# Transformer layer with layer norm, causal rotary attention and gated feed-forward

A Trainium2 kernel in raw Bass, and a series of changes to it. Each change is traced through the code, then its result is given.

The kernel runs one layer on four batches of 512 tokens, each batch in four groups of four heads; `body(b)` walks 14 positions per group, once before the loop, twice inside `Fori` and once after it. The tensor engine interleaves scores for the next group's row maxima, transposed scores, the product with the values, and the output projection and feed-forward of the preceding batch. The vector engine takes row maxima, norms and residual sums, the scalar engine exponentials, tanh and copies out of PSUM, Pool the causal mask, the bf16 splits and the value layout, and SP all DMAs. The banks `m_b[0]` and `m_b[1]` are shared by many steps, and `x2` holds a batch from `add_x` to `store`. Hand-written semaphore counts alone order the engines.

## The inputs

The reference program's inputs, by name, type and shape:

~~~text
L0_attn_X: float32 [4, 512, 128]
L0_attn_W_q: float32 [128, 128]
L0_attn_W_k: float32 [128, 128]
L0_attn_W_v: float32 [128, 128]
L0_attn_W_o: float32 [128, 128]
L0_ffn_w_gate: int32 [384, 128]
L0_ffn_w_up: int32 [384, 128]
L0_ffn_w_down: int32 [128, 384]
~~~

## The kernel

This version passes the check below.

~~~python
from contextlib import ExitStack
import concourse.bass as bass
from concourse import mybir
B, T, D = 4, 512, 128
H, DH = 16, 8
P = 128
NB = T // P
HID = 384
NC = HID // P
UH = 4
G = H // UH
EPS = 1e-5
SCALE = float(DH) ** -0.5
W_SCALE = 1.0 / 127.0
MASKED = -1e30
Q_PART = [0, 0, 0, 1, 1, 2]
K_PART = [0, 1, 2, 0, 1, 0]
TERMS = len(Q_PART)
XR = TERMS * DH
MR = 3
NAT = [(3, a, 1) for a in range(4)] + [(2, a, 1) for a in range(4)] + [(1, 0, 2), (1, 2, 2), (0, 0, 4)]
STS = ([[(a, 0, 0)] for a in range(4)] + [[(a, 1, 0), (a, 3, 384)] for a in range(4)]
       + [[(2 * p, 2, 0), (2 * p + 1, 2, 256)] for p in range(2)])
PLACE = {(a, kb): (n, c) for n, pieces in enumerate(STS) for a, kb, c in pieces}
NN, NS = len(NAT), len(STS)
POS = 14
ST_AT = 4
PV_AT = {3: 0, 5: 1, 7: 3, 9: 2}
def layer_kernel(nc, X_d, WqT, WqsT, WkT, WksT, WvT, WoT, WgT, WuT, WdT, cos_d, sin_d, ident_d, mask_d, out_d):
    F32, BF16, I32 = mybir.dt.float32, mybir.dt.bfloat16, mybir.dt.int32
    ALU, ACT, AX = mybir.AluOpType, mybir.ActivationFunctionType, mybir.AxisListType
    x_v = X_d.rearrange("b (i p) d -> b p i d", p=P)
    out_v = out_d.rearrange("b (i p) d -> b p i d", p=P)
    q_scr = nc.dram_tensor("q_scr", [B, XR + MR, H, T], BF16, kind="Internal").ap()
    k_scr = nc.dram_tensor("k_scr", [B, XR, H, T], BF16, kind="Internal").ap()
    ctx = ExitStack()
    with ctx:
        def sb(name, shape, dt=F32):
            return ctx.enter_context(nc.sbuf_tensor(name, shape, dt))
        def sem(name):
            return ctx.enter_context(nc.semaphore(name))
        def bank(name):
            return ctx.enter_context(nc.psum_tensor(name, [P, T], F32))
        x_sb = sb("x_sb", [P, B * NB, D])
        w_proj = sb("w_proj", [P, 6, D])
        w_int = sb("w_int", [P, 3, HID], I32)
        w_ffn = sb("w_ffn", [P, 3, HID])
        cos, sin = sb("cos", [P, T]), sb("sin", [P, T])
        ident, ident16 = sb("ident", [P, P]), sb("ident16", [P, P], BF16)
        mask, mask16 = sb("mask", [P, P]), sb("mask16", [P, P], BF16)
        minus = sb("minus", [P, T], BF16)
        qx, kx = sb("qx", [P, H, T], BF16), sb("kx", [P, H, T], BF16)
        stats, mean_var, rstd = sb("stats", [P, NB, 6]), sb("mean_var", [P, NB, 2]), sb("rstd", [P, NB])
        stats2, mean_var2, rstd2 = sb("stats2", [P, NB, 6]), sb("mean_var2", [P, NB, 2]), sb("rstd2", [P, NB])
        power = sb("power", [P, NB])
        xn, xnT = sb("xn", [P, NB, D]), sb("xnT", [P, T])
        rot = sb("rot", [P, 4, T])
        rest = sb("rest", [P, 2, T])
        parts = sb("parts", [P, 2, 3, T], BF16)
        v_nat = sb("v_nat", [P, NB, D])
        v_aug = sb("v_aug", [P, NB, H, 32])
        m_row = sb("m_row", [P, UH * NB])
        m_rest = sb("m_rest", [P, UH * NB])
        m_parts = sb("m_parts", [P, 3, UH * NB], BF16)
        mT = sb("mT", [3 * UH * NB, P], BF16)
        pT = sb("pT", [P, 2, NS, T])
        o_sb = sb("o_sb", [P, 2, T])
        denom = sb("denom", [P, NB, 8])
        o_nat, oT = sb("o_nat", [P, NB, D]), sb("oT", [P, T])
        x2, xn2, xn2T = sb("x2", [P, NB, D]), sb("xn2", [P, NB, D]), sb("xn2T", [P, T])
        th, gated = sb("th", [P, T]), sb("gated", [P, T])
        hT = sb("hT", [P, NC, T])
        nat_b = [bank("nat0"), bank("nat1")]
        st_b = [bank("st0"), bank("st1")]
        o_b = [bank("o0"), bank("o1")]
        m_b = [bank("misc0"), bank("misc1")]
        x0_in, x_in, w_in, wi_in = sem("x0_in"), sem("x_in"), sem("w_in"), sem("wi_in")
        c_in, zero_w = sem("c_in"), sem("zero_w")
        ones_in, scr_q, scr_k = sem("ones_in"), sem("scr_q"), sem("scr_k")
        pair_in = [sem("pair0_in"), sem("pair1_in")]
        m_in = [sem("m_in0"), sem("m_in1")]
        stored = sem("stored")
        nat_done, st_done, pv_done, mt_done = sem("nat_done"), sem("st_done"), sem("pv_done"), sem("mt_done")
        xt_done, proj_done, ot_done, ont_done = sem("xt_done"), sem("proj_done"), sem("ot_done"), sem("ont_done")
        wo_done, x2t_done, gu_done, down_done = sem("wo_done"), sem("x2t_done"), sem("gu_done"), sem("down_done")
        max_done, rot_done, const_done = sem("max_done"), sem("rot_done"), sem("const_done")
        ln1, ln2, xn_done, xn2_done = sem("ln1"), sem("ln2"), sem("xn_done"), sem("xn2_done")
        denom_done, onat_done, x2_done = sem("denom_done"), sem("onat_done"), sem("x2_done")
        gated_done, h_done, y_done = sem("gated_done"), sem("h_done"), sem("y_done")
        exp_done, mtc_done, xtc_done, vc_done = sem("exp_done"), sem("mtc_done"), sem("xtc_done"), sem("vc_done")
        oc_done, ontc_done, x2tc_done, tanh_done = sem("oc_done"), sem("ontc_done"), sem("x2tc_done"), sem("tanh_done")
        clear_done, mp, mask_done = sem("clear_done"), sem("mp"), sem("mask_done")
        split, va_done, rs1_done, rs2_done = sem("split"), sem("va_done"), sem("rs1_done"), sem("rs2_done")
        MASKS = 5
        MP, SPLIT = 4, 5
        block = ctx.enter_context(nc.Block())
        @block.tensor
        def _(pe):
            def nat_step(u, g, i):
                j, a0, n = NAT[i]
                w = P * (j + 1)
                out = nat_b[(i + g * NN) % 2]
                pe.wait_ge(max_done, u * NN + i - 1) if not (isinstance(u, int) and u * NN + i < 2) else None
                o3 = out[:, 0:n * w].rearrange("p (a k) -> p a k", a=n)
                pe.matmul(o3[:, :, P * j:w], ident16[:, :],
                          mask16[:, :].unsqueeze(1).broadcast_to([P, n, P]) if n > 1 else mask16[:, :].unsqueeze(1),
                          start=True, stop=False, skip_group_check=True)
                for a in range(n):
                    h = UH * g + a0 + a
                    mm = pe.matmul(o3[:, a, :], qx[:, h, P * j:P * j + P], kx[:, h, 0:w],
                                   start=False, stop=True, skip_group_check=True)
                mm.then_inc(nat_done, 1)
            def st_step(u, b, g, i):
                if i == 0:
                    pe.wait_ge(m_in[g % 2], 16 * (G // 2 * b + g // 2 + 1))
                if not (isinstance(u, int) and u * NS + i < 2):
                    pe.wait_ge(exp_done, u * NS + i - 1)
                for a, kb, c in STS[i]:
                    h = UH * g + a
                    mm = pe.matmul(st_b[i % 2][:, c:c + T - P * kb], kx[:, h, P * kb:P * kb + P],
                                   qx[:, h, P * kb:T], start=True, stop=True)
                mm.then_inc(st_done, 1)
            def pv_step(u, g, kb, b, first):
                need = {0: 1, 1: 3, 3: 3, 2: 5}[kb]
                pe.wait_ge(mask_done, u * MASKS + need)
                if kb == 0 and g == 0:
                    pe.wait_ge(va_done, b + 1)
                if kb == 0 and g % 2 == 0 and not first:
                    pe.wait_ge(oc_done, 2 * b + g // 2 - 1)
                for a in range(UH):
                    n, c = PLACE[a, kb]
                    mm = pe.matmul(o_b[g // 2][32 * a:32 * a + 32, P * kb:T], v_aug[:, kb, UH * g + a, :],
                                   pT[:, g % 2, n, c:c + T - P * kb],
                                   start=(g % 2 == 0 and kb == 0), stop=(g % 2 == 1 and kb == 2),
                                   skip_group_check=True)
                if kb == 2:
                    mm.then_inc(pv_done, 1)
            def max_T(u):
                n = MP * (u + 1) if isinstance(u, int) else pe.to_reg(MP * (u + 1))
                pe.wait_ge(const_done, 1)
                pe.wait_ge(mp, n)
                pe.transpose(m_b[0][0:3 * UH * NB, 0:P // 2].bitcast(BF16),
                             m_parts[:, :, :].rearrange("p c m -> p (c m)"), ident16[:, :]).then_inc(mt_done, 1)
            def four_T(out, src, done):
                for i in range(NB):
                    mm = pe.transpose(out[:, P * i:P * i + P], src(i), ident[:, :])
                mm.then_inc(done, 1)
            def xn_T(b):
                pe.wait_ge(xn_done, b + 1)
                four_T(m_b[1], lambda i: xn[:, i, :], xt_done)
            def project(b, n):
                if n == 0:
                    pe.wait_ge(xtc_done, b + 1)
                if n < 4:
                    pe.matmul(m_b[n % 2][:, :], w_proj[:, n, :], xnT[:, :], start=True, stop=True).then_inc(proj_done, 1)
                else:
                    for i in range(NB):
                        mm = pe.matmul(m_b[0][:, P * i:P * i + P], xnT[:, P * i:P * i + P], w_proj[:, 4, :],
                                       start=True, stop=True)
                    mm.then_inc(proj_done, 1)
            def o_T(b, t):
                pe.wait_ge(oc_done, 2 * b + t + 1)
                four_T(m_b[1], lambda i: o_sb[:, t, P * i:P * i + P], ot_done)
            def on_T(b):
                pe.wait_ge(onat_done, 2 * b + 2)
                four_T(m_b[0], lambda i: o_nat[:, i, :], ont_done)
            def w_o(b):
                pe.wait_ge(ontc_done, b + 1)
                for i in range(NB):
                    mm = pe.matmul(m_b[1][:, P * i:P * i + P], oT[:, P * i:P * i + P], w_proj[:, 5, :],
                                   start=True, stop=True)
                mm.then_inc(wo_done, 1)
            def xn2_T(b):
                pe.wait_ge(xn2_done, b + 1)
                four_T(m_b[1], lambda i: xn2[:, i, :], x2t_done)
            def gate_up(b, c):
                if c == 0:
                    pe.wait_ge(x2tc_done, b + 1)
                else:
                    pe.wait_ge(h_done, NC * b + c)
                for n in range(2):
                    pe.matmul(m_b[n][:, :], w_ffn[:, n, P * c:P * c + P], xn2T[:, :],
                              start=True, stop=True).then_inc(gu_done, 1)
            def down(b):
                pe.wait_ge(h_done, NC * b + NC)
                for i in range(NB):
                    for c in range(NC):
                        mm = pe.matmul(m_b[0][:, P * i:P * i + P], hT[:, c, P * i:P * i + P],
                                       w_ffn[:, 2, P * c:P * c + P], start=(c == 0), stop=(c == NC - 1))
                mm.then_inc(down_done, 1)
            def body(b, first, last):
                for g in range(G):
                    u = b * G + g
                    for p in range(POS):
                        if p < NN and not (last and g == G - 1):
                            ng = (g + 1) % G
                            nb_ = b + 1 if g == G - 1 else b
                            if p == 0 and ng % 2 == 0:
                                pe.wait_ge(pair_in[ng // 2], 32 * (nb_ + 1))
                            nat_step(u + 1, ng, p)
                        if p in PV_AT and not (first and g == 0):
                            pv_step(u - 1, (g - 1) % G, PV_AT[p], b - 1 if g == 0 else b,
                                    first if g else False)
                        if p == 1:
                            if g == 0 and not first:
                                pe.wait_ge(mtc_done, u)
                            if g == 1 and not last:
                                pe.wait_ge(rot_done, 4 * (b + 1) + 3)
                            if g == 1 and last:
                                pe.wait_ge(mtc_done, u)
                            if g == 2 and not last:
                                pe.wait_ge(vc_done, b + 2)
                            if g == 2 and last:
                                pe.wait_ge(ontc_done, b)
                            if g == 3 and not first:
                                pe.wait_ge(h_done, NC * (b - 1) + 2)
                            if g == 3 and first:
                                pe.wait_ge(mtc_done, u)
                            max_T(u)
                        if g == 0 and not last:
                            if p == 3:
                                xn_T(b + 1)
                            if p == 5:
                                pe.wait_ge(mtc_done, u + 1)
                                project(b + 1, 0)
                            if p == 6:
                                project(b + 1, 1)
                            if p == 8:
                                pe.wait_ge(rot_done, 4 * (b + 1) + 1)
                                project(b + 1, 2)
                            if p == 9:
                                pe.wait_ge(rot_done, 4 * (b + 1) + 2)
                                project(b + 1, 3)
                        if g == 0 and not first and p == 12:
                            if last:
                                pe.wait_ge(h_done, NC * (b - 1))
                            else:
                                pe.wait_ge(rot_done, 4 * (b + 1) + 4)
                            o_T(b - 1, 0)
                        if g == 1 and not first:
                            if p == 3:
                                pe.wait_ge(onat_done, 2 * (b - 1) + 1)
                                o_T(b - 1, 1)
                            if p == 6:
                                pe.wait_ge(mtc_done, u + 1)
                                on_T(b - 1)
                            if p == 9:
                                w_o(b - 1)
                        if g == 1 and not last and p == 11:
                            if first:
                                pe.wait_ge(mtc_done, u + 1)
                            else:
                                pe.wait_ge(ontc_done, b)
                            project(b + 1, 4)
                        if g == 2 and not first:
                            if p == 4:
                                xn2_T(b - 1)
                            if p == 6:
                                pe.wait_ge(mtc_done, u + 1)
                                gate_up(b - 1, 0)
                            if p == 10:
                                gate_up(b - 1, 1)
                        if g == 3 and not first:
                            if p == 4:
                                pe.wait_ge(mtc_done, u + 1)
                                gate_up(b - 1, 2)
                            if p == 9:
                                down(b - 1)
                        if p >= ST_AT:
                            st_step(u, b, g, p - ST_AT)
            pe.wait_ge(const_done, 2)
            xn_T(0)
            pe.wait_ge(w_in, 16 * 6)
            project(0, 0)
            project(0, 1)
            pe.wait_ge(rot_done, 1)
            project(0, 2)
            pe.wait_ge(rot_done, 2)
            project(0, 3)
            pe.wait_ge(rot_done, 3)
            project(0, 4)
            pe.wait_ge(ones_in, 32)
            pe.wait_ge(pair_in[0], 32)
            for i in range(NN):
                nat_step(0, 0, i)
            pe.wait_ge(vc_done, 1)
            pe.wait_ge(rot_done, 4)
            pe.wait_ge(const_done, 3)
            body(0, True, False)
            with pe.Fori(1, B - 1) as b:
                body(b, False, False)
            body(B - 1, False, True)
            for kb in (0, 1, 3, 2):
                pv_step(B * G - 1, G - 1, kb, B - 1, False)
            pe.wait_ge(h_done, NC * (B - 1))
            o_T(B - 1, 0)
            pe.wait_ge(onat_done, 2 * B - 1)
            o_T(B - 1, 1)
            pe.wait_ge(y_done, B - 1)
            on_T(B - 1)
            w_o(B - 1)
            xn2_T(B - 1)
            for c in range(NC):
                gate_up(B - 1, c)
            down(B - 1)
        @block.vector
        def _(dve):
            def row_max(u, g, i):
                j, a0, n = NAT[i]
                w = P * (j + 1)
                dve.wait_ge(nat_done, u * NN + i + 1)
                if i == 0 and not (isinstance(u, int) and u == 0):
                    dve.wait_ge(mp, MP * u)
                dve.reduce_max(m_row[:, NB * a0 + j:NB * (a0 + n - 1) + j + 1:NB],
                               nat_b[(i + g * NN) % 2][:, 0:n * w].rearrange("p (a k) -> p a k", a=n),
                               AX.X).then_inc(max_done, 1)
            def moments(b, src, st, mv, step):
                for i in range(NB):
                    last = dve.bn_stats(st[:, i, :], src(i))
                last.then_inc(step, 1)
                n = 2 * b + 1 if isinstance(b, int) else dve.to_reg(2 * b + 1)
                dve.wait_ge(x0_in, 16)
                dve.wait_ge(step, n)
                for i in range(NB):
                    last = dve.bn_aggr(mv[:, i, :], st[:, i, :])
                last.then_inc(step, 1)
            def centre(b, src, mv, rs, dst, rstd_done, done):
                dve.wait_ge(rstd_done, 2 * b + 2)
                for i in range(NB):
                    last = dve.tensor_scalar(dst[:, i, :], src(i), mv[:, i, 0:1], rs[:, i:i + 1],
                                             ALU.subtract, ALU.mult)
                last.then_inc(done, 1)
            xs = x_sb[:, :, :].rearrange("p (b i) d -> p b i d", b=B)
            def moments1(b):
                moments(b, lambda i: xs[:, b, i, :], stats, mean_var, ln1)
            def centre1(b):
                if not (isinstance(b, int) and b == 0):
                    dve.wait_ge(xt_done, b)
                centre(b, lambda i: xs[:, b, i, :], mean_var, rstd, xn, rs1_done, xn_done)
            def moments2(b):
                moments(b, lambda i: x2[:, i, :], stats2, mean_var2, ln2)
            def centre2(b):
                centre(b, lambda i: x2[:, i, :], mean_var2, rstd2, xn2, rs2_done, xn2_done)
            def rotate(b, n):
                dve.wait_ge(proj_done, 5 * b + n + 1)
                if n % 2 == 0 and not (isinstance(b, int) and b == 0):
                    dve.wait_ge(split, SPLIT * (2 * (b - 1) + n // 2) + 1)
                dve.tensor_tensor(rot[:, n, :], m_b[n % 2][:, :], (cos if n % 2 == 0 else sin)[:, :],
                                  ALU.mult).then_inc(rot_done, 1)
            def normalise(b, t):
                dve.wait_ge(ot_done, 2 * b + t + 1)
                o4 = m_b[1][:, :].rearrange("p (i a s e) -> p i a s e", i=NB, a=UH, s=2)
                dn = denom[:, :, :].rearrange("p i (a s) -> p i a s", s=2)
                dve.reciprocal(dn, o4[:, :, :, :, DH]).then_inc(denom_done, 1)
                dve.wait_ge(denom_done, 2 * b + t + 1)
                on = o_nat[:, :, :].rearrange("p i (t s a e) -> p i t s a e", t=2, s=2, a=UH)
                for s in range(2):
                    last = dve.tensor_tensor(on[:, :, t, s, :, :], o4[:, :, :, s, 0:DH],
                                             dn[:, :, :, s].unsqueeze(3).broadcast_to([P, NB, UH, DH]), ALU.mult)
                last.then_inc(onat_done, 1)
            def add_x(b):
                dve.wait_ge(wo_done, b + 1)
                xs = x_sb[:, :, :].rearrange("p (b n) d -> p b (n d)", b=B)
                dve.tensor_tensor(x2[:, :, :].rearrange("p i d -> p (i d)"), m_b[1][:, :], xs[:, b, :],
                                  ALU.add).then_inc(x2_done, 1)
                dve.wait_ge(x2_done, b + 1)
            def hidden(b, c):
                dve.wait_ge(tanh_done, NC * b + c + 1)
                dve.scalar_tensor_tensor(gated[:, :], th[:, :], 1.0, m_b[0][:, :], ALU.add,
                                         ALU.mult).then_inc(gated_done, 1)
                dve.wait_ge(gated_done, NC * b + c + 1)
                dve.wait_ge(gu_done, 2 * (NC * b + c) + 2)
                dve.scalar_tensor_tensor(hT[:, c, :], gated[:, :], 0.5, m_b[1][:, :], ALU.mult,
                                         ALU.mult).then_inc(h_done, 1)
            def add_y(b):
                dve.wait_ge(down_done, b + 1)
                x2f = x2[:, :, :].rearrange("p i d -> p (i d)")
                dve.tensor_tensor(x2f, m_b[0][:, :], x2f, ALU.add).then_inc(y_done, 1)
            def body(b, first, last):
                for g in range(G):
                    u = b * G + g
                    for p in range(POS):
                        if p < NN and not (last and g == G - 1):
                            row_max(u + 1, (g + 1) % G, p)
                        if g == 0 and not last:
                            if p == 0:
                                moments1(b + 1)
                            if p == 2:
                                centre1(b + 1)
                            if p in (5, 6, 8, 9):
                                rotate(b + 1, (5, 6, 8, 9).index(p))
                        if g == 0 and p == 12 and not first:
                            normalise(b - 1, 0)
                        if g == 1 and not first:
                            if p == 3:
                                normalise(b - 1, 1)
                            if p == 9:
                                add_x(b - 1)
                                moments2(b - 1)
                        if g == 2 and not first and p == 3:
                            centre2(b - 1)
                        if g == 2 and not first and p in (6, 10):
                            hidden(b - 1, (6, 10).index(p))
                        if g == 3 and not first:
                            if p == 4:
                                hidden(b - 1, 2)
                            if p == 9:
                                add_y(b - 1)
            dve.wait_ge(x0_in, 16)
            moments1(0)
            centre1(0)
            dve.wait_ge(c_in, 64)
            dve.tensor_copy(ident16[:, :], ident[:, :]).then_inc(const_done, 1)
            dve.tensor_copy(mask16[:, :], mask[:, :]).then_inc(const_done, 1)
            for n in range(4):
                rotate(0, n)
            dve.wait_ge(wi_in, 16 * 3)
            dve.tensor_scalar(w_ffn[:, :, :], w_int[:, :, :], W_SCALE, None, ALU.mult).then_inc(const_done, 1)
            dve.wait_ge(x_in, 16 * (B - 1))
            for i in range(NN):
                row_max(0, 0, i)
            body(0, True, False)
            with dve.Fori(1, B - 1) as b:
                body(b, False, False)
            body(B - 1, False, True)
            normalise(B - 1, 0)
            normalise(B - 1, 1)
            dve.wait_ge(stored, 16 * (B - 1))
            add_x(B - 1)
            moments2(B - 1)
            centre2(B - 1)
            for c in range(NC):
                hidden(B - 1, c)
            add_y(B - 1)
        @block.scalar
        def _(act):
            def exp_step(u, g, i):
                act.wait_ge(st_done, u * NS + i + 1)
                if i == 0 and not (isinstance(u, int) and u < 2):
                    act.wait_ge(pv_done, u - 1)
                w = 512
                act.activation(pT[:, g % 2, i, 0:w], st_b[i % 2][:, 0:w], ACT.Exp, scale=SCALE).then_inc(exp_done, 1)
            def copy_out(dst, src, wait, n, done):
                act.wait_ge(wait, n)
                act.activation(dst, src, ACT.Copy).then_inc(done, 1)
            def max_rows(u, b, g):
                if not (isinstance(u, int) and u == 0):
                    act.wait_ge(m_in[(g - 1) % 2], 16 * (G // 2 * b + (g + 1) // 2))
                copy_out(mT[:, :], m_b[0][0:3 * UH * NB, 0:P // 2].bitcast(BF16), mt_done, u + 1, mtc_done)
            def xn_T(b):
                if not (isinstance(b, int) and b == 0):
                    act.wait_ge(proj_done, 5 * b)
                copy_out(xnT[:, :], m_b[1][:, :], xt_done, b + 1, xtc_done)
            def v_copy(b):
                if not (isinstance(b, int) and b == 0):
                    act.wait_ge(va_done, b)
                copy_out(v_nat[:, :, :].rearrange("p i d -> p (i d)"), m_b[0][:, :], proj_done, 5 * b + 5, vc_done)
            def o_copy(b, t):
                copy_out(o_sb[:, t, :], o_b[t][:, :], pv_done, G * b + 2 * t + 2, oc_done)
            def on_T(b):
                copy_out(oT[:, :], m_b[0][:, :], ont_done, b + 1, ontc_done)
            def xn2_T(b):
                copy_out(xn2T[:, :], m_b[1][:, :], x2t_done, b + 1, x2tc_done)
            def tanh(b, c):
                act.wait_ge(gu_done, 2 * (NC * b + c) + 1)
                act.activation(th[:, :], m_b[0][:, :], ACT.Tanh, scale=0.5).then_inc(tanh_done, 1)
            def body(b, first, last):
                for g in range(G):
                    u = b * G + g
                    for p in range(POS):
                        if p == 0 and g == 3:
                            o_copy(b, 0)
                        if p == 1:
                            max_rows(u, b, g)
                        if g == 0 and not last and p == 3:
                            xn_T(b + 1)
                        if g == 0 and not first and p == 9:
                            o_copy(b - 1, 1)
                        if g == 1 and not first and p == 6:
                            on_T(b - 1)
                        if g == 1 and not last and p == 11:
                            v_copy(b + 1)
                        if g == 2 and not first:
                            if p == 4:
                                xn2_T(b - 1)
                            if p in (6, 10):
                                tanh(b - 1, (6, 10).index(p))
                        if g == 3 and not first and p == 4:
                            tanh(b - 1, 2)
                        if p >= ST_AT:
                            exp_step(u, g, p - ST_AT)
            xn_T(0)
            v_copy(0)
            body(0, True, False)
            with act.Fori(1, B - 1) as b:
                body(b, False, False)
            body(B - 1, False, True)
            o_copy(B - 1, 1)
            on_T(B - 1)
            xn2_T(B - 1)
            for c in range(NC):
                tanh(B - 1, c)
        @block.gpsimd
        def _(pool):
            def wait(signal, n):
                if not isinstance(n, int):
                    n = pool.to_reg(n)
                    pool.wait_ge(clear_done, 1)
                pool.wait_ge(signal, n)
            def split_max(u):
                wait(max_done, NN * (u + 1))
                if not (isinstance(u, int) and u == 0):
                    wait(mt_done, u)
                pool.tensor_copy(m_parts[:, 0, :], m_row[:, :]).then_inc(mp, 1)
                wait(mp, MP * u + 1)
                pool.tensor_tensor(m_rest[:, :], m_row[:, :], m_parts[:, 0, :], ALU.subtract).then_inc(mp, 1)
                wait(mp, MP * u + 2)
                pool.tensor_copy(m_parts[:, 1, :], m_rest[:, :]).then_inc(mp, 1)
                wait(mp, MP * u + 3)
                pool.tensor_tensor(m_parts[:, 2, :], m_rest[:, :], m_parts[:, 1, :], ALU.subtract).then_inc(mp, 1)
            def causal(u, g, n):
                lo, hi, cols, need = [(0, 4, [0], 4), (4, 8, [0, 384], 8), (8, 10, [0, 256], 10)][n]
                wait(exp_done, NS * u + need)
                for c in cols:
                    v = pT[:, g % 2, lo:hi, c:c + P]
                    pool.affine_select(out=v, in_=v, compare_op=ALU.is_ge, fill=0.0, base=0,
                                       pattern=[[0, hi - lo], [1, P]], channel_multiplier=-1).then_inc(mask_done, 1)
            def lay_values(b, first):
                wait(vc_done, b + 1)
                if not first:
                    wait(pv_done, G * b)
                va = v_aug[:, :, :, :].rearrange("p k (t s a) e -> p (k t) s a e", t=2, s=2)
                vn = v_nat[:, :, :].rearrange("p k (t s a e) -> p (k t) s a e", t=2, s=2, a=UH)
                for s in range(2):
                    last = pool.tensor_copy(va[:, :, s, :, 16 * s:16 * s + DH], vn[:, :, s, :, :])
                last.then_inc(va_done, 1)
            def split_rot(b, w):
                n = SPLIT * (2 * b + w)
                q = rest[:, w, :]
                wait(rot_done, 4 * b + 2 * w + 2)
                if not (isinstance(b, int) and b == 0):
                    wait((scr_q, scr_k)[w], 16 * TERMS * b)
                pool.tensor_tensor(q, rot[:, 2 * w, :], rot[:, 2 * w + 1, :], ALU.add).then_inc(split, 1)
                wait(split, n + 1)
                pool.tensor_copy(parts[:, w, 0, :], q).then_inc(split, 1)
                wait(split, n + 2)
                pool.tensor_tensor(q, q, parts[:, w, 0, :], ALU.subtract).then_inc(split, 1)
                wait(split, n + 3)
                pool.tensor_copy(parts[:, w, 1, :], q).then_inc(split, 1)
                wait(split, n + 4)
                pool.tensor_tensor(parts[:, w, 2, :], q, parts[:, w, 1, :], ALU.subtract).then_inc(split, 1)
            def root(b, mv, rs, step, done):
                wait(step, 2 * b + 2)
                pool.tensor_scalar(rs[:, :], mv[:, :, 1], EPS, None, ALU.add).then_inc(done, 1)
                wait(done, 2 * b + 1)
                pool.tensor_tensor(rs[:, :], rs[:, :], power[:, :], ALU.pow).then_inc(done, 1)
            def root1(b):
                if not (isinstance(b, int) and b == 0):
                    wait(xn_done, b)
                root(b, mean_var, rstd, ln1, rs1_done)
            def root2(b):
                root(b, mean_var2, rstd2, ln2, rs2_done)
            def body(b, first, last):
                for g in range(G):
                    u = b * G + g
                    if g == 0 and not last:
                        root1(b + 1)
                    if g == 2 and not first:
                        root2(b - 1)
                    causal(u, g, 0)
                    if not (last and g == G - 1):
                        split_max(u + 1)
                    if g == 1 and not last:
                        split_rot(b + 1, 1)
                    causal(u, g, 1)
                    causal(u, g, 2)
                    if g == 0:
                        lay_values(b, first)
                        if not last:
                            split_rot(b + 1, 0)
            pool.memset(minus[:, :], -1.0).then_inc(clear_done, 1)
            pool.memset(power[:, :], -0.5).then_inc(clear_done, 1)
            pool.memset(kx[:, :, :].rearrange("p h t -> p (h t)").bitcast(F32), 0.0).then_inc(clear_done, 1)
            pool.memset(qx[:, :, :].rearrange("p h t -> p (h t)").bitcast(F32), 0.0).then_inc(clear_done, 1)
            wait(clear_done, 4)
            root1(0)
            split_rot(0, 0)
            split_rot(0, 1)
            pool.memset(v_aug[:, :, :, :], 0.0).then_inc(clear_done, 1)
            wait(clear_done, 5)
            va = v_aug[:, :, :, :].rearrange("p k (t s a) e -> p (k t) s a e", t=2, s=2)
            for s in range(2):
                last = pool.memset(va[:, :, s, :, 16 * s + DH:16 * s + DH + 1], 1.0)
            last.then_inc(clear_done, 1)
            split_max(0)
            body(0, True, False)
            with pool.Fori(1, B - 1) as b:
                body(b, False, False)
            body(B - 1, False, True)
            root2(B - 1)
        @block.sync
        def _(sp):
            def scratch(b, w):
                sp.wait_ge(split, SPLIT * (2 * b + w + 1))
                scr, part, done = ((q_scr, Q_PART, scr_q), (k_scr, K_PART, scr_k))[w]
                for t in range(TERMS):
                    sp.dma_start(scr[b, DH * t:DH * t + DH].rearrange("i h c -> h i c"),
                                 parts[:, w, part[t], :]).then_inc(done, 16)
            def load_pair(b, t):
                if not (isinstance(b, int) and b == 0):
                    sp.wait_ge(st_done, NS * (G * (b - 1) + 2 * t + 2))
                sp.wait_ge(scr_q, 16 * TERMS * (b + 1))
                sp.wait_ge(scr_k, 16 * TERMS * (b + 1))
                sp.dma_start(qx[0:XR + MR, 8 * t:8 * t + 8, :], q_scr[b, :, 8 * t:8 * t + 8, :]).then_inc(pair_in[t], 16)
                sp.dma_start(kx[0:XR, 8 * t:8 * t + 8, :], k_scr[b, :, 8 * t:8 * t + 8, :]).then_inc(pair_in[t], 16)
            def max_rows(u, g):
                sp.wait_ge(mtc_done, u + 1)
                sp.dma_start(qx[XR:XR + MR, UH * g:UH * g + UH, :], mT[:, :]).then_inc(m_in[g % 2], 16)
            def store(b):
                sp.wait_ge(y_done, b + 1)
                sp.dma_start(out_v[b], x2[:, :, :]).then_inc(stored, 16)
                n = 16 * (b + 1) if isinstance(b, int) else sp.to_reg(16 * (b + 1))
                sp.wait_ge(zero_w, 16 * B)
                sp.wait_ge(stored, n)
            def body(b, first, last):
                for g in range(G):
                    max_rows(b * G + g, g)
                    if g == 0 and not first:
                        load_pair(b, 1)
                    if g == 1 and not last:
                        scratch(b + 1, 0)
                    if g == 2 and not last:
                        scratch(b + 1, 1)
                        load_pair(b + 1, 0)
                    if g == 3 and not first:
                        store(b - 1)
            sp.dma_start(x_sb[:, 0:NB, :], x_v[0]).then_inc(x0_in, 16)
            for dst, src in ((ident, ident_d), (mask, mask_d), (cos, cos_d), (sin, sin_d)):
                sp.dma_start(dst[:, :], src).then_inc(c_in, 16)
            for n, src in enumerate((WqT, WqsT, WkT, WksT, WvT, WoT)):
                sp.dma_start(w_proj[:, n, :], src).then_inc(w_in, 16)
            sp.dma_start(w_int[:, 0, :], WgT).then_inc(wi_in, 16)
            sp.dma_start(w_int[:, 1, :], WuT).then_inc(wi_in, 16)
            sp.dma_start(w_int[:, 2, :].rearrange("p (c d) -> p c d", c=NC),
                         WdT.rearrange("(c p) d -> p c d", p=P)).then_inc(wi_in, 16)
            for b in range(1, B):
                sp.dma_start(x_sb[:, NB * b:NB * b + NB, :], x_v[b]).then_inc(x_in, 16)
            sp.wait_ge(clear_done, 4)
            sp.dma_start(kx[XR:XR + MR, 0:8, :], minus[0:24, :]).then_inc(ones_in, 16)
            sp.dma_start(kx[XR:XR + MR, 8:16, :], minus[0:24, :]).then_inc(ones_in, 16)
            for b in range(B):
                sp.dma_start(q_scr[b, XR:XR + MR], qx[64:64 + MR, :, :]).then_inc(zero_w, 16)
            sp.wait_ge(zero_w, 16 * B)
            scratch(0, 0)
            scratch(0, 1)
            load_pair(0, 0)
            load_pair(0, 1)
            body(0, True, False)
            with sp.Fori(1, B - 1) as b:
                body(b, False, False)
            body(B - 1, False, True)
            store(B - 1)
def kernel(**inputs):
    import numpy as np
    import concourse.bacc as bacc
    from concourse import mybir as mb
    from concourse.bass_utils import run_bass_kernel_spmd as run
    def turned(name, order=None):
        w = np.asarray(inputs[name])
        return np.ascontiguousarray((w if order is None else w[order]).T)
    swap = np.arange(D) ^ 1
    arrays = {
        "x": np.ascontiguousarray(inputs["L0_attn_X"]),
        "wq": turned("L0_attn_W_q"), "wqs": turned("L0_attn_W_q", swap),
        "wk": turned("L0_attn_W_k"), "wks": turned("L0_attn_W_k", swap),
        "wv": turned("L0_attn_W_v"), "wo": turned("L0_attn_W_o"),
        "wg": turned("L0_ffn_w_gate"), "wu": turned("L0_ffn_w_up"), "wd": turned("L0_ffn_w_down"),
    }
    theta = np.float32(10000.0) ** (np.float32(-2.0) * np.arange(DH // 2, dtype=np.float32) / np.float32(DH))
    angle = np.arange(T, dtype=np.float32)[None, :] * theta.astype(np.float32)[:, None]
    row = (np.arange(D) % DH) // 2
    sign = np.where(np.arange(D) % 2 == 0, -1.0, 1.0).astype(np.float32)[:, None]
    arrays["cos"] = np.cos(angle)[row].astype(np.float32)
    arrays["sin"] = (np.sin(angle)[row] * sign).astype(np.float32)
    arrays["ident"] = np.eye(P, dtype=np.float32)
    arrays["mask"] = np.triu(np.full((P, P), MASKED, np.float32), 1)
    nc = bacc.Bacc("TRN2", target_bir_lowering=False, num_devices=1)
    args = [nc.dram_tensor(f"in_{n}", a.shape, mb.dt.from_np(a.dtype), kind="ExternalInput").ap()
            for n, a in arrays.items()]
    args.append(nc.dram_tensor("out_0", (B, T, D), mb.dt.float32, kind="ExternalOutput").ap())
    layer_kernel(nc, *args)
    r = run(nc, [{f"in_{n}": a for n, a in arrays.items()}], core_ids=[0])
    return r.results[0]["out_0"]
~~~

## The check

Each version is built for the chip and then run in the instruction-level simulator with its race detector on. The run must end, and the outputs must be finite and agree with the reference within bounds. A version can fail by a data race (a PSUM bank conflict among them), a semaphore race, a deadlock, NaN or inf, wrong values, a read of memory that it has not written, or a refusal by the build. The simulator fills memory that was never written with NaN and refuses most reads of bytes that still belong to an earlier tile.

## Change 1, to the kernel above

~~~diff
--- before.py
+++ after.py
@@ -204,6 +204,7 @@
                         if p == 1:
                             if g == 0 and not first:
                                 pe.wait_ge(mtc_done, u)
+                                pe.wait_ge(y_done, b - 1)
                             if g == 1 and not last:
                                 pe.wait_ge(rot_done, 4 * (b + 1) + 3)
                             if g == 1 and last:
@@ -366,6 +367,8 @@
                 dve.wait_ge(x2_done, b + 1)
             def hidden(b, c):
                 dve.wait_ge(tanh_done, NC * b + c + 1)
+                if not (isinstance(b, int) and b == 0) and c == 0:
+                    dve.wait_ge(down_done, b)
                 dve.scalar_tensor_tensor(gated[:, :], th[:, :], 1.0, m_b[0][:, :], ALU.add,
                                          ALU.mult).then_inc(gated_done, 1)
                 dve.wait_ge(gated_done, NC * b + c + 1)
@@ -619,9 +622,6 @@
             def store(b):
                 sp.wait_ge(y_done, b + 1)
                 sp.dma_start(out_v[b], x2[:, :, :]).then_inc(stored, 16)
-                n = 16 * (b + 1) if isinstance(b, int) else sp.to_reg(16 * (b + 1))
-                sp.wait_ge(zero_w, 16 * B)
-                sp.wait_ge(stored, n)
             def body(b, first, last):
                 for g in range(G):
                     max_rows(b * G + g, g)
@@ -660,6 +660,7 @@
                 body(b, False, False)
             body(B - 1, False, True)
             store(B - 1)
+            sp.wait_ge(stored, 16 * B)
 def kernel(**inputs):
     import numpy as np
     import concourse.bacc as bacc
~~~

The change adds a `y_done` wait before group 0's `max_T` and a `down_done` wait in `hidden`, and replaces the `zero_w` and `stored` waits inside `store` by one final `stored` wait. Two things are to be checked: whether `max_T` writes `m_b[0]` only after the preceding `add_y` has read it, and whether every `add_x` writes `x2` only after the preceding store has read it.

`down(b - 2)` fills `m_b[0]` at group 3, position 9 of `body(b - 1)`, `add_y(b - 2)` reads it, and group 0's `max_T` in `body(b)` writes next. `pe.wait_ge(y_done, b - 1)` needs one increment from each `add_y` up to `b - 2`, so that read is over. In `body(1)` no `add_y` precedes.

`store(0)` is issued in `body(1)` on all 16 DMA engines, both sides having 128 rows. `load_pair(2, 1)` follows on the same queue in `body(2)`; its `kx` load has 48 rows and also uses 16. The Trainium skill (DMA: Bandwidth & Descriptors) states that, within one engine's queue, a completed later descriptor means the earlier one has finished reading. The tensor engine awaits `pair_in[1]` at 96 in group 1 before `w_o(1)` raises `wo_done` for `add_x(1)`. For `add_x(2)` the chain is `store(1)`, `load_pair(3, 1)` and 128.

No load follows `store(2)`. There `dve.wait_ge(stored, 16 * (B - 1))` holds `add_x(3)` until 48, all 16 increments of three stores.

Verdict: it passes the check.

Result: the version passed the check.

## Change 2, on top of change 1

~~~diff
--- before.py
+++ after.py
@@ -203,23 +203,18 @@
                                     first if g else False)
                         if p == 1:
                             if g == 0 and not first:
-                                pe.wait_ge(mtc_done, u)
                                 pe.wait_ge(y_done, b - 1)
                             if g == 1 and not last:
-                                pe.wait_ge(rot_done, 4 * (b + 1) + 3)
-                            if g == 1 and last:
-                                pe.wait_ge(mtc_done, u)
-                            if g == 2 and not last:
                                 pe.wait_ge(vc_done, b + 2)
-                            if g == 2 and last:
+                            if g == 2 and not first:
                                 pe.wait_ge(ontc_done, b)
                             if g == 3 and not first:
                                 pe.wait_ge(h_done, NC * (b - 1) + 2)
-                            if g == 3 and first:
-                                pe.wait_ge(mtc_done, u)
                             max_T(u)
                         if g == 0 and not last:
                             if p == 3:
+                                if not first:
+                                    pe.wait_ge(h_done, NC * (b - 1))
                                 xn_T(b + 1)
                             if p == 5:
                                 pe.wait_ge(mtc_done, u + 1)
@@ -232,6 +227,9 @@
                             if p == 9:
                                 pe.wait_ge(rot_done, 4 * (b + 1) + 2)
                                 project(b + 1, 3)
+                            if p == 11:
+                                pe.wait_ge(rot_done, 4 * (b + 1) + 3)
+                                project(b + 1, 4)
                         if g == 0 and not first and p == 12:
                             if last:
                                 pe.wait_ge(h_done, NC * (b - 1))
@@ -247,12 +245,6 @@
                                 on_T(b - 1)
                             if p == 9:
                                 w_o(b - 1)
-                        if g == 1 and not last and p == 11:
-                            if first:
-                                pe.wait_ge(mtc_done, u + 1)
-                            else:
-                                pe.wait_ge(ontc_done, b)
-                            project(b + 1, 4)
                         if g == 2 and not first:
                             if p == 4:
                                 xn2_T(b - 1)
@@ -350,6 +342,8 @@
                                   ALU.mult).then_inc(rot_done, 1)
             def normalise(b, t):
                 dve.wait_ge(ot_done, 2 * b + t + 1)
+                if t == 0 and not (isinstance(b, int) and b == 0):
+                    dve.wait_ge(ont_done, b)
                 o4 = m_b[1][:, :].rearrange("p (i a s e) -> p i a s e", i=NB, a=UH, s=2)
                 dn = denom[:, :, :].rearrange("p i (a s) -> p i a s", s=2)
                 dve.reciprocal(dn, o4[:, :, :, :, DH]).then_inc(denom_done, 1)
@@ -361,6 +355,8 @@
                 last.then_inc(onat_done, 1)
             def add_x(b):
                 dve.wait_ge(wo_done, b + 1)
+                if not (isinstance(b, int) and b == 0):
+                    dve.wait_ge(stored, 16 * b)
                 xs = x_sb[:, :, :].rearrange("p (b n) d -> p b (n d)", b=B)
                 dve.tensor_tensor(x2[:, :, :].rearrange("p i d -> p (i d)"), m_b[1][:, :], xs[:, b, :],
                                   ALU.add).then_inc(x2_done, 1)
@@ -428,7 +424,6 @@
             body(B - 1, False, True)
             normalise(B - 1, 0)
             normalise(B - 1, 1)
-            dve.wait_ge(stored, 16 * (B - 1))
             add_x(B - 1)
             moments2(B - 1)
             centre2(B - 1)
@@ -459,6 +454,8 @@
                     act.wait_ge(va_done, b)
                 copy_out(v_nat[:, :, :].rearrange("p i d -> p (i d)"), m_b[0][:, :], proj_done, 5 * b + 5, vc_done)
             def o_copy(b, t):
+                if not (isinstance(b, int) and b == 0):
+                    act.wait_ge(ot_done, 2 * (b - 1) + t + 1)
                 copy_out(o_sb[:, t, :], o_b[t][:, :], pv_done, G * b + 2 * t + 2, oc_done)
             def on_T(b):
                 copy_out(oT[:, :], m_b[0][:, :], ont_done, b + 1, ontc_done)
@@ -466,6 +463,8 @@
                 copy_out(xn2T[:, :], m_b[1][:, :], x2t_done, b + 1, x2tc_done)
             def tanh(b, c):
                 act.wait_ge(gu_done, 2 * (NC * b + c) + 1)
+                if not (isinstance(b, int) and b == 0 and c == 0):
+                    act.wait_ge(gated_done, NC * b + c)
                 act.activation(th[:, :], m_b[0][:, :], ACT.Tanh, scale=0.5).then_inc(tanh_done, 1)
             def body(b, first, last):
                 for g in range(G):
@@ -479,10 +478,10 @@
                             xn_T(b + 1)
                         if g == 0 and not first and p == 9:
                             o_copy(b - 1, 1)
+                        if g == 0 and not last and p == 11:
+                            v_copy(b + 1)
                         if g == 1 and not first and p == 6:
                             on_T(b - 1)
-                        if g == 1 and not last and p == 11:
-                            v_copy(b + 1)
                         if g == 2 and not first:
                             if p == 4:
                                 xn2_T(b - 1)
~~~

The change moves `project(b + 1, 4)` and `v_copy(b + 1)` to group 0, position 11, replaces several waits before `max_T`, and adds waits before `xn_T` and in `normalise`, `add_x`, `o_copy` and `tanh`. Two things are to be checked: whether each `max_T` writes `m_b[0]` only after its previous contents have been read, and whether the `va_done` count awaited by `v_copy` is reachable before the scalar engine's later `exp_step` calls.

Group 1 awaits `vc_done` at `b + 2`, raised once `v_copy(b + 1)` has read `project(b + 1, 4)`. Group 2 awaits `ontc_done` for `on_T`, group 3 `h_done` for `hidden`, group 0 `y_done` for `add_y`. Where `max_T` follows only another `max_T`, the earlier group's first `st_step` has awaited `m_in`, and SP issues that DMA after `sp.wait_ge(mtc_done, u + 1)`. No `max_T` writes `m_b[0]` early.

In `body(0)`, group 0, position 11, the scalar engine reaches `v_copy(1)` before that position's `exp_step`. Positions 4 to 10 have given `exp_done` 7. `v_copy(1)` opens with `act.wait_ge(va_done, b)`: 1 is needed and 0 is there. The first increment ends `lay_values(0)`, which Pool runs after `causal(u, g, 1)` and `causal(u, g, 2)`, needing `exp_done` at 8 and 10.

Pool passes `causal(u, g, 0)` at 4 and stops at 8. The eighth `exp_step` stands behind `v_copy(1)`, `v_copy(1)` waits for Pool, and Pool waits for the eighth `exp_step`: a deadlock.

Verdict: it deadlocks.

Result: the version deadlocked.

~~~text
DeadlockException: Deadlock detected!
simulate(): machine quiescent with 15 timeline(s) still parked — deadlock:
  Core 0: ACT waits for PL, PL waits for ACT.
  The program has branches, so an instruction said to be still to come may never run.
  Core 0: ACT is stuck at I-2352 (EventSemaphore, just before kernel.py:443): va_done (Sem151) is 0 and must be >= 1. PL I-2913 (TensorCopy, kernel.py:537) would add 1, but comes 5 instructions after I-2906, where PL is stuck; 2 more instructions would add to it.
  Core 0: PL is stuck at I-2906 (TensorScalarAffineSelect, kernel.py:528): e
~~~

## Change 3, on top of change 1

~~~diff
--- before.py
+++ after.py
@@ -220,6 +220,8 @@
                             max_T(u)
                         if g == 0 and not last:
                             if p == 3:
+                                if not first:
+                                    pe.wait_ge(h_done, NC * (b - 1))
                                 xn_T(b + 1)
                             if p == 5:
                                 pe.wait_ge(mtc_done, u + 1)
@@ -350,6 +352,8 @@
                                   ALU.mult).then_inc(rot_done, 1)
             def normalise(b, t):
                 dve.wait_ge(ot_done, 2 * b + t + 1)
+                if t == 0 and not (isinstance(b, int) and b == 0):
+                    dve.wait_ge(ont_done, b)
                 o4 = m_b[1][:, :].rearrange("p (i a s e) -> p i a s e", i=NB, a=UH, s=2)
                 dn = denom[:, :, :].rearrange("p i (a s) -> p i a s", s=2)
                 dve.reciprocal(dn, o4[:, :, :, :, DH]).then_inc(denom_done, 1)
@@ -361,6 +365,8 @@
                 last.then_inc(onat_done, 1)
             def add_x(b):
                 dve.wait_ge(wo_done, b + 1)
+                if not (isinstance(b, int) and b == 0):
+                    dve.wait_ge(stored, 16 * b)
                 xs = x_sb[:, :, :].rearrange("p (b n) d -> p b (n d)", b=B)
                 dve.tensor_tensor(x2[:, :, :].rearrange("p i d -> p (i d)"), m_b[1][:, :], xs[:, b, :],
                                   ALU.add).then_inc(x2_done, 1)
@@ -428,7 +434,6 @@
             body(B - 1, False, True)
             normalise(B - 1, 0)
             normalise(B - 1, 1)
-            dve.wait_ge(stored, 16 * (B - 1))
             add_x(B - 1)
             moments2(B - 1)
             centre2(B - 1)
@@ -459,6 +464,8 @@
                     act.wait_ge(va_done, b)
                 copy_out(v_nat[:, :, :].rearrange("p i d -> p (i d)"), m_b[0][:, :], proj_done, 5 * b + 5, vc_done)
             def o_copy(b, t):
+                if not (isinstance(b, int) and b == 0):
+                    act.wait_ge(ot_done, 2 * (b - 1) + t + 1)
                 copy_out(o_sb[:, t, :], o_b[t][:, :], pv_done, G * b + 2 * t + 2, oc_done)
             def on_T(b):
                 copy_out(oT[:, :], m_b[0][:, :], ont_done, b + 1, ontc_done)
@@ -466,6 +473,8 @@
                 copy_out(xn2T[:, :], m_b[1][:, :], x2t_done, b + 1, x2tc_done)
             def tanh(b, c):
                 act.wait_ge(gu_done, 2 * (NC * b + c) + 1)
+                if not (isinstance(b, int) and b == 0 and c == 0):
+                    act.wait_ge(gated_done, NC * b + c)
                 act.activation(th[:, :], m_b[0][:, :], ACT.Tanh, scale=0.5).then_inc(tanh_done, 1)
             def body(b, first, last):
                 for g in range(G):
~~~

The change adds waits before `xn_T` and in `normalise`, `add_x`, `o_copy` and `tanh`, and drops the separate `stored` wait before the last `add_x`. Two things are to be checked: whether every `add_x` writes `x2` only after the preceding store has read it, and whether each added count on `h_done`, `ont_done`, `ot_done` and `gated_done` is reached by work not itself behind that wait.

Each `store` adds 16 to `stored`, and `add_x(b)` now awaits `16 * b`. `store(b)` needs `y_done` at `b + 1`, which `add_y(b)` raises after `add_x(b)`. Only `store(0)` to `store(b - 1)` can have counted, so the total takes all 16 increments of each, and every earlier read of `x2` is over. `add_x(1)`, `add_x(2)` and `add_x(3)` need 16, 32 and 48; the dropped line asked for the same 48.

In `body(b)`, `xn_T(b + 1)` awaits `h_done` at `NC * (b - 1)`, which `down(b - 2)` already awaited in `body(b - 1)`. `normalise(b - 1, 0)` needs `ont_done` at `b - 1`, from `on_T(b - 2)` in `body(b - 1)`, group 1.

`o_copy(b, 0)` in group 3 needs `ot_done` at `2 * b - 1`, from `o_T(b - 1, 0)` in group 0. `o_copy(b - 1, 1)` needs `2 * b - 2`, from `o_T(b - 2, 1)` in `body(b - 1)`. `tanh(b, c)` needs `gated_done` at `NC * b + c`, raised by earlier `hidden` calls whose own `tanh` came before. In `body(1)` the counts that name batch `b - 2` are 0; every other count comes from work ahead of its wait.

Verdict: it passes the check.

Result: the version passed the check.

## Change 4, on top of change 3

~~~diff
--- before.py
+++ after.py
@@ -488,10 +488,10 @@
                             xn_T(b + 1)
                         if g == 0 and not first and p == 9:
                             o_copy(b - 1, 1)
+                        if g == 0 and not last and p == 11:
+                            v_copy(b + 1)
                         if g == 1 and not first and p == 6:
                             on_T(b - 1)
-                        if g == 1 and not last and p == 11:
-                            v_copy(b + 1)
                         if g == 2 and not first:
                             if p == 4:
                                 xn2_T(b - 1)
~~~

The change moves the scalar engine's `v_copy(b + 1)` from group 1 to group 0, both at position 11, leaving the tensor engine's `project(b + 1, 4)` in group 1. Two things are to be checked: whether the `proj_done` count that `v_copy` awaits is reachable before group 0's remaining `exp_step` calls, and whether `lay_values(b)` can raise the awaited `va_done` count by then.

`v_copy(1)` in `body(0)` awaits `proj_done` at `5 * b + 5`, which is 10. Five increments come from `project(0, 0)` to `project(0, 4)`, four from `project(1, 0)` to `project(1, 3)` in group 0. The tenth is `project(1, 4)` in group 1, position 11. Before it the tensor engine must pass the `st_step` of group 0, position 13, which awaits `exp_done` at 8. The scalar engine now meets `v_copy(1)` after the seven `exp_step` calls of positions 4 to 10 and before the eighth, so the count 10 is out of reach.

That fault is not the first met: `act.wait_ge(va_done, b)` stands above `copy_out` in `v_copy`. It needs 1 and finds 0. The first increment ends `lay_values(0)`, which Pool runs after `causal(u, g, 1)` and `causal(u, g, 2)`, needing `exp_done` at 8 and 10.

Pool passes `causal(u, g, 0)` at 4 and stops at `causal(u, g, 1)` with `exp_done` at 7. The eighth `exp_step` is behind `v_copy(1)`, which waits for Pool. The circle is closed and both engines stay parked.

Verdict: it deadlocks.

Result: the version deadlocked.

~~~text
DeadlockException: Deadlock detected!
simulate(): machine quiescent with 15 timeline(s) still parked — deadlock:
  Core 0: ACT waits for PL, PL waits for ACT.
  The program has branches, so an instruction said to be still to come may never run.
  Core 0: ACT is stuck at I-2357 (EventSemaphore, just before kernel.py:453): va_done (Sem151) is 0 and must be >= 1. PL I-2918 (TensorCopy, kernel.py:547) would add 1, but comes 5 instructions after I-2911, where PL is stuck; 2 more instructions would add to it.
  Core 0: PL is stuck at I-2911 (TensorScalarAffineSelect, kernel.py:538): e
~~~

## Change 5, on top of change 3

~~~diff
--- before.py
+++ after.py
@@ -215,8 +215,6 @@
                                 pe.wait_ge(ontc_done, b)
                             if g == 3 and not first:
                                 pe.wait_ge(h_done, NC * (b - 1) + 2)
-                            if g == 3 and first:
-                                pe.wait_ge(mtc_done, u)
                             max_T(u)
                         if g == 0 and not last:
                             if p == 3:
~~~

The change removes the tensor engine's `mtc_done` wait before `max_T` in group 3 of the first body. Two things are to be checked: whether the scalar engine has copied group 2's `max_T` result out of `m_b[0]` before group 3's `max_T` overwrites it, and whether the `m_in[0]` count awaited by group 2's `st_step` is reached only after that copy.

In `body(0)`, group 2, `max_T(2)` is the only writer of `m_b[0]`, because `gate_up` stands under `not first`. The scalar engine's `max_rows` copies the result to `mT` and raises `mtc_done` to 3. `max_T(3)` overwrites the bank at group 3, position 1. Between the two, at group 2, position 4, the tensor engine runs `st_step` with `i == 0` and waits in `pe.wait_ge(m_in[g % 2], 16 * (G // 2 * b + g // 2 + 1))`, which is `m_in[0]` at 32.

`m_in[0]` receives 16 from SP's `max_rows(0, 0)` and 16 from `max_rows(2, 2)`; `max_rows(1, 1)` counts on `m_in[1]`. SP issues `max_rows(2, 2)` only after `sp.wait_ge(mtc_done, u + 1)`, that is 3. The next DMA on `m_in[0]` belongs to `u = 4` and needs `mtc_done` at 5, hence `max_T(4)`, which the tensor engine has not reached.

So 32 is reached only after the third copy has finished reading the bank. The tensor engine passes this wait before `max_T(3)`, and the overwrite is ordered.

Verdict: it passes the check.

Result: the version passed the check.

## Change 6, on top of change 1

~~~diff
--- before.py
+++ after.py
@@ -204,7 +204,6 @@
                         if p == 1:
                             if g == 0 and not first:
                                 pe.wait_ge(mtc_done, u)
-                                pe.wait_ge(y_done, b - 1)
                             if g == 1 and not last:
                                 pe.wait_ge(rot_done, 4 * (b + 1) + 3)
                             if g == 1 and last:
@@ -350,6 +349,8 @@
                                   ALU.mult).then_inc(rot_done, 1)
             def normalise(b, t):
                 dve.wait_ge(ot_done, 2 * b + t + 1)
+                if t == 0 and not (isinstance(b, int) and b == 0):
+                    dve.wait_ge(ont_done, b)
                 o4 = m_b[1][:, :].rearrange("p (i a s e) -> p i a s e", i=NB, a=UH, s=2)
                 dn = denom[:, :, :].rearrange("p i (a s) -> p i a s", s=2)
                 dve.reciprocal(dn, o4[:, :, :, :, DH]).then_inc(denom_done, 1)
@@ -361,14 +362,14 @@
                 last.then_inc(onat_done, 1)
             def add_x(b):
                 dve.wait_ge(wo_done, b + 1)
+                if not (isinstance(b, int) and b == 0):
+                    dve.wait_ge(stored, 16 * b)
                 xs = x_sb[:, :, :].rearrange("p (b n) d -> p b (n d)", b=B)
                 dve.tensor_tensor(x2[:, :, :].rearrange("p i d -> p (i d)"), m_b[1][:, :], xs[:, b, :],
                                   ALU.add).then_inc(x2_done, 1)
                 dve.wait_ge(x2_done, b + 1)
             def hidden(b, c):
                 dve.wait_ge(tanh_done, NC * b + c + 1)
-                if not (isinstance(b, int) and b == 0) and c == 0:
-                    dve.wait_ge(down_done, b)
                 dve.scalar_tensor_tensor(gated[:, :], th[:, :], 1.0, m_b[0][:, :], ALU.add,
                                          ALU.mult).then_inc(gated_done, 1)
                 dve.wait_ge(gated_done, NC * b + c + 1)
~~~

The change removes the `y_done` wait before group 0's `max_T` and the `down_done` wait in `hidden`, and adds an `ont_done` wait to `normalise` and a `stored` wait to `add_x`. Two things are to be checked: whether every `add_x` writes `x2` only after the preceding store has read it, and whether group 0's `max_T` writes `m_b[0]` only after the preceding `add_y` has read it.

`add_x(b)` now awaits `stored` at `16 * b`. `store(b)` must first see `y_done` at `b + 1`, raised by `add_y(b)`, which follows `add_x(b)`. Only `b` stores can have counted, so `add_x(1)`, `add_x(2)` and `add_x(3)` pass at 16, 32 and 48 with every earlier read of `x2` finished.

`add_y(b - 2)` reads `m_b[0]` at group 3, position 9 of `body(b - 1)`. At position 10 comes the eleventh `row_max` for `u = 4 * b`. The Trainium skill (PSUM — Partial Sum Buffer) states that VectorE's queue is strict FIFO, so this `row_max` follows `add_y`. Pool's `split_max(u)` awaits `max_done` at `NN * (u + 1)`, which includes it, before giving any of its four `mp` increments. Group 0's `max_T(u)` awaits those in `pe.wait_ge(mp, n)`, so the bank has been read.

`hidden(b, 0)` rewrites `hT`, read by `down(b - 1)`; `add_y(b - 1)`, earlier on the vector engine, has awaited `down_done` at `b`. The new `ont_done` count in `normalise(b, 0)` comes from `on_T(b - 1)`, one body earlier.

Verdict: it passes the check.

Result: the version passed the check.

## Change 7, on top of change 3

~~~diff
--- before.py
+++ after.py
@@ -352,8 +352,6 @@
                                   ALU.mult).then_inc(rot_done, 1)
             def normalise(b, t):
                 dve.wait_ge(ot_done, 2 * b + t + 1)
-                if t == 0 and not (isinstance(b, int) and b == 0):
-                    dve.wait_ge(ont_done, b)
                 o4 = m_b[1][:, :].rearrange("p (i a s e) -> p i a s e", i=NB, a=UH, s=2)
                 dn = denom[:, :, :].rearrange("p i (a s) -> p i a s", s=2)
                 dve.reciprocal(dn, o4[:, :, :, :, DH]).then_inc(denom_done, 1)
~~~

The change removes the `ont_done` wait from `normalise` at `t == 0`. Two things are to be checked: whether the `ot_done` count that `normalise` still awaits is reached only after the previous batch's `on_T` has finished reading `o_nat`, and whether the same order holds for `normalise(B - 1, 0)` after the last body.

`normalise(b - 1, 0)` in `body(b)` writes `o_nat` after `ot_done` reaches `2 * (b - 1) + 1`, raised by `o_T(b - 1, 0)` at group 0, position 12. The preceding reader, `on_T(b - 2)`, ran on the tensor engine in `body(b - 1)`, group 1, position 6, and raised `ont_done` to `b - 1` when its transposes completed. The scalar engine's `on_T` awaits that count, copies, and raises `ontc_done` to `b - 1`. `w_o(b - 2)` at position 9 waits for this value.

The tensor engine therefore passes position 9 of that group only after `o_nat` has been read, and `o_T(b - 1, 0)` stands later in its program, in the next body. Earlier `o_T` calls give `ot_done` only `2 * (b - 1)`, so the awaited count takes this one. In `body(1)` no earlier batch has used `o_nat`.

`normalise(B - 1, 0)` awaits `ot_done` at 7; six come from batches 0 to 2 and the seventh from `o_T(B - 1, 0)` after the last body. `on_T(2)` ran in `body(3)`, and `w_o(2)` there awaited `ontc_done` at 3, so the order holds.

Verdict: it passes the check.

Result: the version passed the check.
